# A change to a kernel

A Trainium2 kernel in raw Bass. Each change is traced through the code before it is run; then its result is given, and at the end why.

## The inputs

The reference program's inputs, by name, type and shape:

~~~text
L0_attn_x: float32 [4, 512, 128]
L0_attn_w_qkv: float32 [128, 384]
L0_attn_w_proj: float32 [128, 128]
L0_ffn_Wg: float32 [8, 128, 128]
L0_ffn_Wu: float32 [8, 128, 128]
L0_ffn_Wd: float32 [8, 128, 128]
L0_ffn_Wr: float32 [128, 8]
L0_ffn_temperature: float32 [1]
L1_attn_Wq: float32 [128, 128]
L1_attn_bq: float32 [128]
L1_attn_Wk: float32 [128, 128]
L1_attn_bk: float32 [128]
L1_attn_Wv: float32 [128, 128]
L1_attn_bv: float32 [128]
L1_attn_Wo: float32 [128, 128]
L1_attn_bo: float32 [128]
L1_ffn_router_w: float32 [32, 128]
L1_ffn_router_bias: float32 [32]
L1_ffn_gate_w: float32 [32, 128, 128]
L1_ffn_up_w: float32 [32, 128, 128]
L1_ffn_down_w: float32 [32, 128, 128]
L1_ffn_sgate_w: float32 [512, 128]
L1_ffn_sup_w: float32 [512, 128]
L1_ffn_sdown_w: float32 [128, 512]
~~~

## The kernel

This version passes the check below.

~~~python
import math
from contextlib import ExitStack, contextmanager
import numpy as np
import concourse.bass as bass
from concourse import mybir
F32 = mybir.dt.float32
U32 = mybir.dt.uint32
ALU = mybir.AluOpType
ACT = mybir.ActivationFunctionType
AX = mybir.AxisListType.X
P = 128
class Track:
    def __init__(self, sem, step=1):
        self.sem, self.step = sem, step
        self.base, self.local, self.per_iter, self.i = 0, 0, None, None
    def now(self):
        if self.i is None:
            return self.sem, self.base + self.local
        return self.sem, self.i * self.per_iter + (self.base + self.local)
    def mark(self, instruction):
        instruction.then_inc(self.sem, self.step)
        self.local += self.step
        return self.now()
def need(engine, *values):
    for sem, value in values:
        if not (isinstance(value, int) and value <= 0):
            engine.wait_ge(sem, value)
@contextmanager
def loop(nc, count, marks):
    with nc.Fori(0, count) as i:
        for t, n in marks.items():
            t.base, t.local, t.per_iter, t.i = t.base + t.local, 0, n * t.step, i
        yield i
        wrong = {t.sem.name: t.local // t.step for t, n in marks.items() if t.local != n * t.step}
        assert not wrong, f"marks per iteration: {wrong}"
        for t in marks:
            t.base, t.local, t.i = t.base + count * t.per_iter, 0, None
def build(nc, a, out):
    B, S, D = a["x"].shape
    T = B * S
    NT = T // P
    TB = S // P
    GW = 4 * P
    NG = T // GW
    PE, DVE, SCL, POOL, SP = nc.tensor, nc.vector, nc.scalar, nc.gpsimd, nc.sync
    with ExitStack() as ctx:
        tracks = {}
        def sb(name, shape, dt=F32):
            return ctx.enter_context(nc.sbuf_tensor(name, shape, dt))
        def track(name, step=1):
            if name not in tracks:
                tracks[name] = Track(ctx.enter_context(nc.semaphore(name)), step)
            return tracks[name]
        bank = [ctx.enter_context(nc.psum_tensor(f"bank{n}", [P, 512], F32)) for n in range(8)]
        x = sb("x", [P, NT, D])
        xn = sb("xn", [P, NT, D])
        xnT = sb("xnT", [P, T])
        ident = sb("ident", [P, P])
        ident2 = sb("ident2", [P, 64])
        headmask = sb("headmask", [P, 16])
        blockones = sb("blockones", [P, P])
        iota_e = sb("iota_e", [P, 32])
        stats = sb("stats", [P, NT, 6])
        mv = sb("mv", [P, NT, 2])
        rstd = sb("rstd", [P, NT])
        s_x = track("x_loaded", 16)
        s_w = track("small_loaded", 16)
        s_c = track("const_pool")
        s_cv = track("const_dve")
        xr = a["x"].rearrange("b (t p) d -> p (b t) d", p=P)
        s_x.mark(SP.dma_start(x[:, :, :], xr))
        def load(name, shape, src):
            t = sb(name, shape)
            s_w.mark(SCL.dma_start(t[:], src))
            return t
        Wr0 = load("Wr0", [D, 8], a["Wr"])
        temp = load("temp", [P, 1], a["temp"].rearrange("(o a) -> o a", o=1).broadcast_to([P, 1]))
        wqkv = load("wqkv", [D, 3 * D], a["wqkv"])
        wproj = load("wproj", [D, D], a["wproj"])
        Wr1 = load("Wr1", [D, 32], a["WrT"])
        rbias = load("rbias", [P, 32], a["rbias"].rearrange("(o a) -> o a", o=1).broadcast_to([P, 32]))
        wq1, wk1, wv1, wo1 = (load(n, [D, D], a[n]) for n in ("Wq", "Wk", "Wv", "Wo"))
        bq1, bk1 = (load(n, [D, 1], a[n].rearrange("(d o) -> d o", o=1)) for n in ("bq", "bk"))
        bv1, bo1 = (load(n, [P, D], a[n].rearrange("(o d) -> o d", o=1).broadcast_to([P, D])) for n in ("bv", "bo"))
        s_c.mark(POOL.memset(ident[:, :], 0.0))
        s_c.mark(POOL.memset(ident2[:, :], 0.0))
        s_c.mark(POOL.memset(headmask[:, :], 1.0))
        s_c.mark(POOL.iota(iota_e[:, :], pattern=[[1, 32]], base=0, channel_multiplier=0,
                           allow_small_or_imprecise_dtypes=True))
        need(POOL, s_c.now())
        s_c.mark(POOL.affine_select(out=ident[:, :], in_=ident[:, :], compare_op=ALU.not_equal, fill=1.0,
                                    base=0, pattern=[[-1, P]], channel_multiplier=1))
        for base in (0, -64):
            s_c.mark(POOL.affine_select(out=ident2[:, :], in_=ident2[:, :], compare_op=ALU.not_equal, fill=1.0,
                                        base=base, pattern=[[-1, 64]], channel_multiplier=1))
            need(POOL, s_c.now())
        s_c.mark(POOL.affine_select(out=headmask[:, :], in_=headmask[:, :], compare_op=ALU.is_ge, fill=0.0,
                                    base=0, pattern=[[-8, 16]], channel_multiplier=1))
        need(POOL, s_c.now())
        s_c.mark(POOL.affine_select(out=headmask[:, :], in_=headmask[:, :], compare_op=ALU.is_ge, fill=0.0,
                                    base=7, pattern=[[8, 16]], channel_multiplier=-1))
        mhalf = sb("mhalf", [P, NT])
        s_c.mark(POOL.memset(mhalf[:, :], -0.5))
        s_cv.mark(DVE.memset(blockones[0:64, 0:64], 1.0))
        s_cv.mark(DVE.memset(blockones[0:64, 64:P], 0.0))
        s_cv.mark(DVE.memset(blockones[64:P, 0:64], 0.0))
        s_cv.mark(DVE.memset(blockones[64:P, 64:P], 1.0))
        need(DVE, s_w.now())
        s_cv.mark(DVE.reciprocal(temp[:, 0:1], temp[:, 0:1]))
        for e in (PE, SCL, DVE):
            need(e, s_c.now(), s_cv.now(), s_w.now(), s_x.now())
        need(POOL, s_cv.now(), s_w.now(), s_x.now())
        s_res = track("x_updated")
        rs_pow = track("rstd_pow")
        def inverse_std(n, tr):
            need(POOL, tr.mark(DVE.tensor_scalar(rstd[:, 0:n], mv[:, 0:n, 1], 1e-5, None, ALU.add)))
            need(DVE, rs_pow.mark(POOL.tensor_tensor(rstd[:, 0:n], rstd[:, 0:n], mhalf[:, 0:n], ALU.pow)))
        def layernorm_T():
            chain, norm, tr, ev = track("ln_chain"), track("ln_norm"), track("ln_transposed"), track("ln_evacuated")
            for e in (DVE, PE, SCL):
                need(e, s_res.now())
            for t in range(NT):
                chain.mark(DVE.bn_stats(out=stats[:, t, :], in_=x[:, t, :]))
            need(DVE, chain.now())
            for t in range(NT):
                chain.mark(DVE.bn_aggr(out=mv[:, t, :], in_=stats[:, t, :]))
            need(DVE, chain.now())
            inverse_std(NT, chain)
            for t in range(NT):
                norm.mark(DVE.tensor_scalar(xn[:, t, :], x[:, t, :], mv[:, t, 0:1], rstd[:, t:t + 1],
                                            ALU.subtract, ALU.mult))
                if t % 4 == 3:
                    b = bank[t // 4 % 2]
                    need(PE, norm.now())
                    if t // 4 >= 2:
                        need(PE, freed[t // 4 - 2])
                    else:
                        freed = [] if t == 3 else freed
                    for j in range(4):
                        tt = t - 3 + j
                        last = PE.transpose(b[:, j * P:(j + 1) * P], xn[:, tt, :], ident[:, :])
                    tr.mark(last)
                    need(SCL, tr.now())
                    freed.append(ev.mark(SCL.copy(xnT[:, (t - 3) * P:(t + 1) * P], b[:, :])))
            return ev.now()
        wbuf = [sb(f"wbuf{p}", [P, 3, P]) for p in range(2)]
        sg = [sb(f"sg{p}", [P, GW]) for p in range(2)]
        hT = [sb(f"hT{p}", [P, GW]) for p in range(2)]
        wtab = sb("wtab", [P, NT, 36])
        def expert_loop(E, weights, tag, ready):
            ld = [track(f"expert_load{p}", 16) for p in range(2)]
            gate, up, down = track("expert_gate"), track("expert_up"), track("expert_down")
            silu, hid, acc = track("expert_silu"), track("expert_hidden"), s_res
            psG, psU, psO = bank[0:2], bank[2:4], bank[4:6]
            def load(e, p):
                need(SP, down.now())
                ld[p].mark(SP.dma_start(wbuf[p][:, :, :], weights[bass.ds(e, 1), :, :, :]
                                        .rearrange("o p k n -> p (o k) n")))
            def gate_up(p, g, q, gate_free, up_free, hid_loaded):
                cols = slice(g * GW, (g + 1) * GW)
                need(PE, gate_free, hid_loaded)
                gate.mark(PE.matmul(psG[q][:, :], wbuf[p][:, 0, :], xnT[:, cols], start=True, stop=True))
                need(PE, up_free)
                up.mark(PE.matmul(psU[q][:, :], wbuf[p][:, 1, :], xnT[:, cols], start=True, stop=True))
            def finish(e, p, g, q, gate_at, up_at, sg_free, hT_free, acc_before):
                need(SCL, gate_at, sg_free)
                s = silu.mark(SCL.activation(sg[q][:, :], psG[q][:, :], ACT.Silu))
                need(DVE, s, up_at, hT_free)
                h = hid.mark(DVE.tensor_tensor(hT[q][:, :], sg[q][:, :], psU[q][:, :], ALU.mult))
                need(PE, h, acc_before)
                for j in range(4):
                    last = PE.matmul(psO[q][:, j * P:(j + 1) * P], hT[q][:, j * P:(j + 1) * P],
                                     wbuf[p][:, 2, :], start=True, stop=True)
                d = down.mark(last)
                return d
            def add(e, g, q, d):
                need(DVE, d)
                for j in range(4):
                    t = 4 * g + j
                    last = DVE.scalar_tensor_tensor(out=x[:, t, :], in0=psO[q][:, j * P:(j + 1) * P],
                                                    scalar=wtab[:, t, bass.ds(e, 1)], in1=x[:, t, :],
                                                    op0=ALU.mult, op1=ALU.add)
                return acc.mark(last)
            load(0, 0)
            load(1, 1)
            need(PE, ready)
            need(DVE, *([ready]))
            gate_up(0, 0, 0, (None, 0), (None, 0), ld[0].now())
            def body(i, last_pair):
                G = [gate.now()]
                U = [up.now()]
                SI, HI, AC = [silu.now()], [hid.now()], [acc.now()]
                DN = [down.now()]
                loaded1 = ld[1].now()
                for s in range(8):
                    p, g, q = s // 4, s % 4, s % 2
                    e = i * 2 + p
                    last_step = last_pair and s == 7
                    if not last_step:
                        n = s + 1
                        if n == 4:
                            hl = loaded1
                        elif n == 8:
                            hl = ld[0].now()
                        else:
                            hl = (None, 0)
                        gate_up(0 if n in range(4) or n == 8 else 1, n % 4, n % 2, SI[-1], HI[-1], hl)
                        G.append(gate.now())
                        U.append(up.now())
                    d = finish(e, p, g, q, G[s], U[s], HI[-2] if len(HI) > 1 else HI[0],
                               DN[-2] if len(DN) > 1 else DN[0], AC[-2] if len(AC) > 1 else AC[0])
                    SI.append(silu.now())
                    HI.append(hid.now())
                    DN.append(d)
                    AC.append(add(e, g, q, d))
                    if s in (3, 7) and not last_pair:
                        load(i * 2 + 2 + p, p)
            with loop(nc, E // 2 - 1, {gate: 8, up: 8, down: 8, silu: 8, hid: 8, acc: 8, ld[0]: 1, ld[1]: 1}) as i:
                body(i, False)
            body(E // 2 - 1, True)
        r = {n: sb(f"r_{n}", [P, NT, 32]) for n in ("a", "b", "c", "d")}
        top = sb("top", [P, NT, 8])
        topi = sb("topi", [P, NT, 8], U32)
        topf = sb("topf", [P, NT, 8])
        red = {n: sb(f"red_{n}", [P, NT]) for n in ("a", "b", "c", "d")}
        def chained(tr, engine, instruction):
            v = tr.mark(instruction)
            need(engine, v)
            return v
        def logits(W, E, xT_at, tag):
            pe = track("route_logits")
            need(PE, xT_at)
            for t in range(NT):
                last = PE.matmul(bank[2][:, t * E:(t + 1) * E], xnT[:, t * P:(t + 1) * P], W[:, :],
                                 start=True, stop=True)
            return pe.mark(last)
        def bcast(ap2, n):
            return ap2.unsqueeze(2).broadcast_to([P, NT, n])
        def top_mask(tr, scores, E, k, mask, tmp):
            for t in range(NT):
                v = tr.mark(DVE.max(out=top[:, t, :], in_=scores[:, t, 0:E]))
            need(DVE, v)
            for t in range(NT):
                v = tr.mark(DVE.max_index(out=topi[:, t, :], in_max=top[:, t, :], in_values=scores[:, t, 0:E]))
            need(DVE, v)
            chained(tr, DVE, DVE.tensor_copy(topf[:, :, :], topi[:, :, :]))
            io = iota_e[:, 0:E].unsqueeze(1).broadcast_to([P, NT, E])
            for n in range(k):
                dst = mask if n == 0 else tmp
                chained(tr, DVE, DVE.tensor_tensor(dst[:, :, 0:E], io, bcast(topf[:, :, n], E), ALU.is_equal))
                if n:
                    chained(tr, DVE, DVE.tensor_tensor(mask[:, :, 0:E], mask[:, :, 0:E], tmp[:, :, 0:E], ALU.add))
        def ffn0(tag):
            E = 8
            CENTER, LOWER, UPPER = 1.0 / math.e, 0.5 - math.log(4.0 / 3.0), 0.5
            xT = layernorm_T()
            dv, ac = track(f"route_dve"), track(f"route_act")
            lg = logits(Wr0, E, xT, tag)
            z, inh, w, fb = (r[n][:, :, 0:E] for n in "abcd")
            ps = bank[2][:, 0:NT * E].rearrange("p (t e) -> p t e", e=E)
            need(DVE, lg)
            v = dv.mark(DVE.tensor_scalar(z, ps, temp[:, 0:1], None, ALU.mult))
            need(SCL, v)
            v = ac.mark(SCL.activation(z, z, ACT.Exp, scale=-1.0))
            need(DVE, v)
            c = lambda ins: chained(dv, DVE, ins)
            c(DVE.tensor_scalar(z, z, 1.0, None, ALU.add))
            c(DVE.reciprocal(inh, z))
            c(DVE.tensor_scalar(z, inh, CENTER, None, ALU.subtract))
            c(DVE.tensor_scalar(w, z, -1.0, None, ALU.mult))
            v = c(DVE.tensor_tensor(z, z, w, ALU.max))
            need(SCL, v)
            ac.mark(SCL.activation(w, z, ACT.Exp, scale=-10.0))
            v = ac.mark(SCL.activation(fb, z, ACT.Exp, scale=-1.0 / 0.3))
            need(DVE, v)
            c(DVE.tensor_scalar(z, inh, LOWER, None, ALU.is_ge))
            c(DVE.tensor_tensor(w, w, z, ALU.mult))
            c(DVE.tensor_scalar(z, inh, UPPER, None, ALU.is_le))
            c(DVE.tensor_tensor(w, w, z, ALU.mult))
            c(DVE.tensor_reduce(out=red["a"][:, :], in_=w, axis=AX, op=ALU.add))
            c(DVE.tensor_scalar(red["a"][:, :], red["a"][:, :], 1e-8, None, ALU.is_lt))
            c(DVE.tensor_scalar(red["b"][:, :], red["a"][:, :], -1.0, 1.0, ALU.mult, ALU.add))
            top_mask(dv, r["d"], E, 2, r["a"], r["b"])
            c(DVE.tensor_tensor(fb, fb, z, ALU.mult))
            c(DVE.tensor_reduce(out=red["c"][:, :], in_=fb, axis=AX, op=ALU.add))
            c(DVE.tensor_scalar(red["c"][:, :], red["c"][:, :], 1e-8, None, ALU.max))
            c(DVE.reciprocal(red["c"][:, :], red["c"][:, :]))
            c(DVE.tensor_tensor(red["c"][:, :], red["c"][:, :], red["a"][:, :], ALU.mult))
            c(DVE.tensor_tensor(fb, fb, bcast(red["c"][:, :], E), ALU.mult))
            c(DVE.tensor_tensor(w, w, bcast(red["b"][:, :], E), ALU.mult))
            c(DVE.tensor_tensor(w, w, fb, ALU.add))
            c(DVE.tensor_reduce(out=red["c"][:, :], in_=w, axis=AX, op=ALU.add))
            c(DVE.tensor_scalar(red["c"][:, :], red["c"][:, :], 1e-8, None, ALU.max))
            c(DVE.reciprocal(red["c"][:, :], red["c"][:, :]))
            c(DVE.tensor_scalar(red["c"][:, :], red["c"][:, :], 0.5, None, ALU.mult))
            v = c(DVE.tensor_tensor(wtab[:, :, 0:E], w, bcast(red["c"][:, :], E), ALU.mult))
            expert_loop(E, a["ffn0_w"], tag, v)
        def ffn1(tag):
            E = 32
            xT = layernorm_T()
            dv, ac = track(f"route_dve"), track(f"route_act")
            lg = logits(Wr1, E, xT, tag)
            z, w, sc = (r[n][:, :, :] for n in "abd")
            ps = bank[2][:, 0:NT * E].rearrange("p (t e) -> p t e", e=E)
            need(DVE, lg)
            c = lambda ins: chained(dv, DVE, ins)
            c(DVE.tensor_tensor(z, ps, rbias[:, :].unsqueeze(1).broadcast_to([P, NT, E]), ALU.add))
            c(DVE.tensor_reduce(out=red["a"][:, :], in_=z, axis=AX, op=ALU.max))
            v = c(DVE.tensor_tensor(z, z, bcast(red["a"][:, :], E), ALU.subtract))
            need(SCL, v)
            v = ac.mark(SCL.activation(z, z, ACT.Exp))
            need(DVE, v)
            c(DVE.tensor_reduce(out=red["a"][:, :], in_=z, axis=AX, op=ALU.add))
            c(DVE.reciprocal(red["a"][:, :], red["a"][:, :]))
            c(DVE.tensor_tensor(sc, z, bcast(red["a"][:, :], E), ALU.mult))
            top_mask(dv, r["d"], E, 4, r["a"], r["b"])
            c(DVE.tensor_tensor(sc, sc, z, ALU.mult))
            c(DVE.tensor_reduce(out=red["a"][:, :], in_=sc, axis=AX, op=ALU.add))
            c(DVE.tensor_scalar(red["a"][:, :], red["a"][:, :], 1e-12, None, ALU.max))
            c(DVE.reciprocal(red["a"][:, :], red["a"][:, :]))
            c(DVE.tensor_scalar(red["a"][:, :], red["a"][:, :], 0.5, None, ALU.mult))
            c(DVE.tensor_tensor(wtab[:, :, 0:E], sc, bcast(red["a"][:, :], E), ALU.mult))
            v = c(DVE.memset(wtab[:, :, E:E + 4], 0.5))
            expert_loop(E + 4, a["ffn1_w"], tag, v)
        H, HD, M = 16, 8, 64
        NP2 = H // 2
        R = S // M
        qT, kT, svT = sb("qT", [P, S]), sb("kT", [P, S]), sb("svT", [P, S])
        v_sb = sb("v_sb", [P, TB, D])
        klm, qlm = sb("klm", [P, M]), sb("qlm", [P, M])
        KB, QB = sb("KB", [P, H, M]), sb("QB", [P, H, M])
        E1 = sb("E1", [P, H, M])
        E1T = sb("E1T", [P, NP2, S])
        m1, s1 = sb("m1", [P, H]), sb("s1", [P, TB, H])
        E3 = [sb(f"E3_{p}", [P, S]) for p in range(2)]
        E3T = [sb(f"E3T_{p}", [P, S]) for p in range(2)]
        m3, s3 = sb("m3", [P, NP2]), sb("s3", [P, NP2])
        Kc, Kbd, KTbd = sb("Kc", [P, NP2, M]), sb("Kbd", [P, NP2, P]), sb("KTbd", [P, NP2, P])
        KTc = sb("KTc", [P, NP2, M])
        m2, s2, rden = sb("m2", [P, NP2]), sb("s2", [P, NP2]), sb("rden", [P, NP2])
        Ac, Tc = sb("Ac", [P, NP2, M]), sb("Tc", [P, NP2, M])
        Abd, Pbd = sb("Abd", [P, NP2, P]), sb("Pbd", [P, NP2, P])
        y = sb("y", [P, NP2, HD])
        WB = sb("WB", [P, NP2, 2 * HD])
        sv = sb("sv", [P, TB, D])
        xbT = sb("xbT", [P, S])
        I7, I15, I13 = sb("I7", [P, M]), sb("I15", [P, M]), sb("I13", [P, M])
        def pairs(ap2):
            return ap2.unsqueeze(1).broadcast_to([P, NP2, M])
        def attn0():
            pe, dv, ac = track("a0_pe"), track("a0_dve"), track("a0_act")
            need(SCL, layernorm_T())
            def V(ins):
                return chained(dv, DVE, ins)
            def A(ins):
                return chained(ac, SCL, ins)
            for t in (Kbd, Abd, Pbd):
                V(DVE.memset(t[:, :, :], 0.0))
            V(DVE.memset(WB[:, :, :], 0.0))
            for t, f in ((I7, 7.0), (I15, 15.0), (I13, 3.25)):
                V(DVE.tensor_scalar(t[:, :], ident2[:, :], f, None, ALU.mult))
            def to_blocks(dst, src, n=M):
                V(DVE.tensor_copy(dst[0:64, :, 0:n], src[0:64]))
                return V(DVE.tensor_copy(dst[64:P, :, n:2 * n], src[64:P]))
            def pv(b):
                return b[:, :].rearrange("p (k m) -> p k m", m=M)
            def batch(b):
                need(SCL, pe.now(), dv.now())
                A(SCL.copy(xbT[:, :], xnT[:, bass.ds(b * S, S)]))
                need(PE, ac.now())
                PE.matmul(bank[1][:, :], wqkv[:, 0:D], xbT[:, :], start=True, stop=True)
                PE.matmul(bank[2][:, :], wqkv[:, D:2 * D], xbT[:, :], start=True, stop=True)
                for j in range(TB):
                    last = PE.matmul(bank[3][:, j * P:(j + 1) * P], xbT[:, j * P:(j + 1) * P], wqkv[:, 2 * D:3 * D],
                                     start=True, stop=True)
                need(SCL, pe.mark(last))
                A(SCL.mul(qT[:, :], bank[1][:, :], HD ** -0.5))
                A(SCL.copy(kT[:, :], bank[2][:, :]))
                A(SCL.copy(v_sb[:, :, :], bank[3][:, :].rearrange("p (j d) -> p j d", d=D)))
                need(DVE, ac.now())
                for src, lm, dst in ((qT, qlm, QB), (kT, klm, KB)):
                    V(DVE.tensor_reduce(out=lm[:, :], in_=src[:, :].rearrange("p (m r) -> p m r", r=R), axis=AX, op=ALU.add))
                    V(DVE.tensor_scalar(lm[:, :], lm[:, :], 1.0 / R, None, ALU.mult))
                    V(DVE.tensor_tensor(dst[:, :, :], lm[:, :].unsqueeze(1).broadcast_to([P, H, M]),
                                        headmask[:, :].unsqueeze(2).broadcast_to([P, H, M]), ALU.mult))
                need(PE, dv.now())
                for k in range(NP2):
                    last = PE.matmul(bank[0][:, k * M:(k + 1) * M], QB[:, 2 * k:2 * k + 2, :], klm[:, :], start=True, stop=True)
                need(DVE, pe.mark(last))
                V(DVE.tensor_reduce(out=m2[:, :], in_=pv(bank[0]), axis=AX, op=ALU.max))
                V(DVE.tensor_tensor(Kc[:, :, :], pv(bank[0]), m2[:, :].unsqueeze(2).broadcast_to([P, NP2, M]), ALU.subtract))
                need(SCL, dv.now())
                A(SCL.activation(Kc[:, :, :], Kc[:, :, :], ACT.Exp))
                need(DVE, ac.now())
                V(DVE.tensor_reduce(out=s2[:, :], in_=Kc[:, :, :], axis=AX, op=ALU.add))
                V(DVE.reciprocal(s2[:, :], s2[:, :]))
                V(DVE.tensor_tensor(Kc[:, :, :], Kc[:, :, :], s2[:, :].unsqueeze(2).broadcast_to([P, NP2, M]), ALU.mult))
                to_blocks(Kbd, Kc)
                need(PE, dv.now(), ac.now())
                PE.matmul(bank[0][:, :], blockones[:, :], Kc[:, :, :], start=True, stop=True)
                for k in range(NP2):
                    last = PE.transpose(bank[1 + k // 4][:, k % 4 * P:(k % 4 + 1) * P], Kbd[:, k, :], ident[:, :])
                need(DVE, pe.mark(last))
                V(DVE.tensor_reduce(out=rden[:, :], in_=pv(bank[0]), axis=AX, op=ALU.max))
                V(DVE.reciprocal(rden[:, :], rden[:, :]))
                for h in range(2):
                    V(DVE.tensor_copy(KTbd[:, 4 * h:4 * h + 4, :], bank[1 + h][:, :].rearrange("p (k m) -> p k m", m=P)))
                V(DVE.tensor_copy(KTc[0:64, :, :], KTbd[0:64, :, 0:64]))
                V(DVE.tensor_copy(KTc[64:P, :, :], KTbd[64:P, :, 64:P]))
                need(PE, dv.now())
                for k in range(NP2):
                    last = PE.matmul(bank[0][:, k * M:(k + 1) * M], KTbd[:, k, :], KTc[:, k, :], start=True, stop=True)
                need(DVE, pe.mark(last))
                V(DVE.tensor_tensor(Ac[:, :, :], pv(bank[0]), rden[:, :].unsqueeze(2).broadcast_to([P, NP2, M]), ALU.mult))
                for k in range(NP2):
                    q = k % 2
                    need(PE, dv.now(), ac.now())
                    need(DVE, pe.mark(PE.matmul(bank[2][:, :], QB[:, 2 * k:2 * k + 2, :], kT[:, :], start=True, stop=True)))
                    V(DVE.tensor_reduce(out=m3[:, k:k + 1], in_=bank[2][:, :], axis=AX, op=ALU.max, negate=True))
                    need(SCL, dv.now())
                    A(SCL.activation(E3[q][:, :], bank[2][:, :], ACT.Exp, bias=m3[:, k:k + 1], accum_out=s3[:, k:k + 1]))
                    need(PE, ac.now())
                    for j in range(TB):
                        last = PE.transpose(bank[3][:, j * P:(j + 1) * P], E3[q][:, j * P:(j + 1) * P], ident[:, :])
                    need(SCL, pe.mark(last))
                    A(SCL.copy(E3T[q][:, :], bank[3][:, :]))
                    need(PE, ac.now())
                    for j in range(TB):
                        last = PE.matmul(bank[4][:, k * 16:(k + 1) * 16], E3T[q][:, j * P:(j + 1) * P],
                                         v_sb[:, j, k * 16:(k + 1) * 16], start=(j == 0), stop=(j == TB - 1))
                    pe.mark(last)
                need(DVE, pe.now(), ac.now())
                V(DVE.reciprocal(s3[:, :], s3[:, :]))
                kv = bank[4][:, 0:P].rearrange("p (k d) -> p k d", d=2 * HD)
                for h in range(2):
                    rows = slice(64 * h, 64 * h + 64)
                    V(DVE.tensor_tensor(y[rows, :, :], kv[rows, :, HD * h:HD * h + HD],
                                        s3[rows, :].unsqueeze(2).broadcast_to([64, NP2, HD]), ALU.mult))
                for n in range(6):
                    to_blocks(Abd, Ac)
                    V(DVE.scalar_tensor_tensor(out=Tc[:, :, :], in0=Ac[:, :, :], scalar=-1.0, in1=pairs(I7[:, :]),
                                               op0=ALU.mult, op1=ALU.add))
                    for c, diag in ((-1.0, I15), (-0.25, I13)):
                        need(PE, dv.now())
                        for k in range(NP2):
                            last = PE.matmul(bank[0][:, k * M:(k + 1) * M], Abd[:, k, :], Tc[:, k, :], start=True, stop=True)
                        need(DVE, pe.mark(last))
                        V(DVE.scalar_tensor_tensor(out=Tc[:, :, :], in0=pv(bank[0]), scalar=c, in1=pairs(diag[:, :]),
                                                   op0=ALU.mult, op1=ALU.add))
                    to_blocks(Pbd, Tc)
                    need(PE, dv.now())
                    for k in range(NP2):
                        last = PE.matmul(bank[1][:, k * HD:(k + 1) * HD], Pbd[:, k, :], y[:, k, :], start=True, stop=True)
                    if n < 5:
                        for k in range(NP2):
                            last = PE.matmul(bank[0][:, k * M:(k + 1) * M], Abd[:, k, :], Tc[:, k, :], start=True, stop=True)
                    need(DVE, pe.mark(last))
                    V(DVE.tensor_copy(y[:, :, :], bank[1][:, 0:64].rearrange("p (k d) -> p k d", d=HD)))
                    if n < 5:
                        V(DVE.tensor_copy(Ac[:, :, :], pv(bank[0])))
                need(PE, dv.now())
                for k in range(NP2):
                    last = PE.matmul(bank[1][:, k * HD:(k + 1) * HD], Kbd[:, k, :], y[:, k, :], start=True, stop=True)
                need(DVE, pe.mark(last))
                kv = bank[1][:, 0:64].rearrange("p (k d) -> p k d", d=HD)
                for h in range(2):
                    rows = slice(64 * h, 64 * h + 64)
                    V(DVE.tensor_tensor(WB[rows, :, HD * h:HD * h + HD], kv[rows, :, :],
                                        rden[rows, :].unsqueeze(2).broadcast_to([64, NP2, HD]), ALU.mult))
                for j in range(TB):
                    need(PE, dv.now(), ac.now())
                    for h in range(2):
                        last = PE.matmul(bank[2 + h][:, :], qT[:, j * P:(j + 1) * P], KB[:, 8 * h:8 * h + 8, :], start=True, stop=True)
                    need(DVE, pe.mark(last))
                    for h in range(2):
                        hs = slice(8 * h, 8 * h + 8)
                        V(DVE.tensor_reduce(out=m1[:, hs], in_=pv(bank[2 + h]), axis=AX, op=ALU.max))
                        V(DVE.tensor_tensor(E1[:, hs, :], pv(bank[2 + h]), m1[:, hs].unsqueeze(2).broadcast_to([P, 8, M]), ALU.subtract))
                    need(SCL, dv.now())
                    A(SCL.activation(E1[:, :, :], E1[:, :, :], ACT.Exp))
                    need(DVE, ac.now())
                    V(DVE.tensor_reduce(out=s1[:, j, :], in_=E1[:, :, :], axis=AX, op=ALU.add))
                    need(PE, dv.now(), ac.now())
                    for h in range(2):
                        for k in range(4):
                            last = PE.transpose(bank[4 + h][:, k * P:(k + 1) * P], E1[:, 2 * (4 * h + k):2 * (4 * h + k) + 2, :], ident[:, :])
                    need(SCL, pe.mark(last))
                    for h in range(2):
                        A(SCL.copy(E1T[:, 4 * h:4 * h + 4, j * P:(j + 1) * P], bank[4 + h][:, :].rearrange("p (k t) -> p k t", t=P)))
                V(DVE.reciprocal(s1[:, :, :], s1[:, :, :]))
                need(PE, dv.now(), ac.now())
                for j in range(TB):
                    for k in range(NP2):
                        last = PE.matmul(bank[0][:, j * P + k * 16:j * P + (k + 1) * 16], E1T[:, k, j * P:(j + 1) * P], WB[:, k, :],
                                         start=True, stop=True)
                need(DVE, pe.mark(last))
                V(DVE.tensor_tensor(sv[:, :, :].rearrange("p j (h d) -> p (j h) d", d=HD),
                                    bank[0][:, :].rearrange("p (g d) -> p g d", d=HD),
                                    s1[:, :, :].rearrange("p j h -> p (j h)").unsqueeze(2).broadcast_to([P, TB * H, HD]), ALU.mult))
                need(PE, dv.now())
                for j in range(TB):
                    last = PE.transpose(bank[1][:, j * P:(j + 1) * P], sv[:, j, :], ident[:, :])
                need(SCL, pe.mark(last))
                A(SCL.copy(svT[:, :], bank[1][:, :]))
                need(PE, ac.now())
                for j in range(TB):
                    last = PE.matmul(bank[2][:, j * P:(j + 1) * P], svT[:, j * P:(j + 1) * P], wproj[:, :], start=True, stop=True)
                need(DVE, pe.mark(last))
                xs = x[:, bass.ds(b * TB, TB), :]
                dv.mark(DVE.tensor_tensor(xs, bank[2][:, :].rearrange("p (j d) -> p j d", d=D), xs, ALU.add))
                need(DVE, dv.now())
            marks = CNT["attn0"]
            with loop(nc, B, {pe: marks[0], dv: marks[1], ac: marks[2]}) as b:
                batch(b)
            return dv.now(), ac.now(), pe.now()
        NW = 2 * S // P - 1
        vw = sb("vw", [P, NW, D])
        Ew = [sb(f"Ew{p}", [P, P]) for p in range(2)]
        EwT = [sb(f"EwT{p}", [P, P]) for p in range(2)]
        mw, sw = sb("mw", [P, NW]), sb("sw", [P, NW])
        def attn1():
            pe, dv, ac = track("a1_pe"), track("a1_dve"), track("a1_act")
            need(SCL, layernorm_T())
            SC = 1.0 / math.sqrt(8.0)
            def V(ins):
                return chained(dv, DVE, ins)
            def A(ins):
                return chained(ac, SCL, ins)
            def batch(b):
                need(SCL, pe.now(), dv.now())
                A(SCL.copy(xbT[:, :], xnT[:, bass.ds(b * S, S)]))
                need(PE, ac.now())
                PE.matmul(bank[1][:, :], wq1[:, :], xbT[:, :], start=True, stop=True)
                PE.matmul(bank[2][:, :], wk1[:, :], xbT[:, :], start=True, stop=True)
                for w in range(NW):
                    last = PE.matmul(bank[3 + w // 4][:, w % 4 * P:(w % 4 + 1) * P], xbT[:, w * 64:w * 64 + P], wv1[:, :],
                                     start=True, stop=True)
                need(SCL, pe.mark(last))
                need(DVE, pe.now())
                A(SCL.activation(qT[:, :], bank[1][:, :], ACT.Identity, bias=bq1[:, 0:1]))
                A(SCL.activation(kT[:, :], bank[2][:, :], ACT.Identity, bias=bk1[:, 0:1]))
                for g, n in ((0, 4), (1, NW - 4)):
                    V(DVE.tensor_tensor(vw[:, 4 * g:4 * g + n, :], bank[3 + g][:, 0:n * P].rearrange("p (w d) -> p w d", d=D),
                                        bv1[:, :].unsqueeze(1).broadcast_to([P, n, D]), ALU.add))
                for n, w in enumerate([0, 2, 4, 6, 1, 3, 5]):
                    q = n % 2
                    win = slice(w * 64, w * 64 + P)
                    need(PE, dv.now(), ac.now())
                    need(DVE, pe.mark(PE.matmul(bank[6][:, 0:P], qT[:, win], kT[:, win], start=True, stop=True)))
                    V(DVE.tensor_reduce(out=mw[:, w:w + 1], in_=bank[6][:, 0:P], axis=AX, op=ALU.max))
                    V(DVE.tensor_scalar(mw[:, w:w + 1], mw[:, w:w + 1], -SC, None, ALU.mult))
                    need(SCL, dv.now())
                    A(SCL.activation(Ew[q][:, :], bank[6][:, 0:P], ACT.Exp, bias=mw[:, w:w + 1], scale=SC, accum_out=sw[:, w:w + 1]))
                    need(DVE, ac.now())
                    V(DVE.reciprocal(sw[:, w:w + 1], sw[:, w:w + 1]))
                    V(DVE.tensor_scalar(Ew[q][:, :], Ew[q][:, :], sw[:, w:w + 1], None, ALU.mult))
                    need(PE, dv.now())
                    need(SCL, pe.mark(PE.transpose(bank[0][:, 0:P], Ew[q][:, :], ident[:, :])))
                    A(SCL.copy(EwT[q][:, :], bank[0][:, 0:P]))
                    need(PE, ac.now())
                    pe.mark(PE.matmul(bank[7][:, win], vw[:, w, :], EwT[q][:, :], start=(n == 0), stop=(n == NW - 1),
                                      skip_group_check=True))
                need(SCL, pe.now())
                A(SCL.copy(svT[:, 0:64], bank[7][:, 0:64]))
                A(SCL.mul(svT[:, 64:S - 64], bank[7][:, 64:S - 64], 0.5))
                A(SCL.copy(svT[:, S - 64:S], bank[7][:, S - 64:S]))
                need(PE, ac.now())
                for j in range(TB):
                    last = PE.matmul(bank[1][:, j * P:(j + 1) * P], svT[:, j * P:(j + 1) * P], wo1[:, :], start=True, stop=True)
                need(DVE, pe.mark(last))
                xs = x[:, bass.ds(b * TB, TB), :]
                V(DVE.tensor_tensor(xs, bank[1][:, :].rearrange("p (j d) -> p j d", d=D), xs, ALU.add))
                V(DVE.tensor_tensor(xs, xs, bo1[:, :].unsqueeze(1).broadcast_to([P, TB, D]), ALU.add))
            marks = CNT["attn1"]
            with loop(nc, B, {pe: marks[0], dv: marks[1], ac: marks[2]}) as b:
                batch(b)
            return dv.now(), ac.now(), pe.now()
        ffn0("f0a")
        attn0()
        ffn0("f0b")
        ffn1("f1a")
        attn1()
        ffn1("f1b")
        s_out = track("stored", 16)
        need(SP, s_res.now())
        s_out.mark(SP.dma_start(out.rearrange("b (t p) d -> p (b t) d", p=P), x[:, :, :]))
        need(SP, s_out.now())
CNT = {"attn0": (58, 109, 34), "attn1": (23, 32, 20)}
_X = "x wqkv wproj Wr temp WrT rbias Wq Wk Wv Wo bq bk bv bo ffn0_w ffn1_w".split()
def kernel(**inputs):
    import numpy as _np
    import concourse.bacc as _bacc
    from concourse import mybir as _mybir
    from concourse.bass_utils import run_bass_kernel_spmd as _run
    i = {k: _np.asarray(v) for k, v in inputs.items()}
    t = lambda w: w.transpose(0, 2, 1)
    rows = lambda w: w.reshape(4, P, w.shape[1])
    g0, u0, d0 = (i[f"L0_ffn_{n}"] for n in ("Wg", "Wu", "Wd"))
    g1 = _np.concatenate([t(i["L1_ffn_gate_w"]), t(rows(i["L1_ffn_sgate_w"]))])
    u1 = _np.concatenate([t(i["L1_ffn_up_w"]), t(rows(i["L1_ffn_sup_w"]))])
    d1 = _np.concatenate([t(i["L1_ffn_down_w"]), i["L1_ffn_sdown_w"].T.reshape(4, P, P)])
    a = {
        "x": i["L0_attn_x"], "wqkv": i["L0_attn_w_qkv"], "wproj": i["L0_attn_w_proj"],
        "Wr": i["L0_ffn_Wr"], "temp": i["L0_ffn_temperature"],
        "WrT": i["L1_ffn_router_w"].T, "rbias": i["L1_ffn_router_bias"],
        "Wq": i["L1_attn_Wq"], "Wk": i["L1_attn_Wk"], "Wv": i["L1_attn_Wv"], "Wo": i["L1_attn_Wo"],
        "bq": i["L1_attn_bq"], "bk": i["L1_attn_bk"], "bv": i["L1_attn_bv"], "bo": i["L1_attn_bo"],
        "ffn0_w": _np.stack([g0, u0, d0], axis=2),
        "ffn1_w": _np.stack([g1, u1, d1], axis=2),
    }
    nc = _bacc.Bacc("TRN2", target_bir_lowering=False, num_devices=1)
    arrays, aps = {}, {}
    for name in _X:
        v = _np.ascontiguousarray(a[name])
        arrays[f"in_{name}"] = v
        aps[name] = nc.dram_tensor(f"in_{name}", v.shape, _mybir.dt.from_np(v.dtype), kind="ExternalInput").ap()
    out = nc.dram_tensor("out", a["x"].shape, _mybir.dt.float32, kind="ExternalOutput").ap()
    build(nc, aps, out)
    return _run(nc, [arrays], core_ids=[0]).results[0]["out"]
~~~

## The check

Each version is built for the chip and then run in the instruction-level simulator with its race detector on. The run must end, and the outputs must be finite and agree with the reference within bounds. A version can fail by a data race, a semaphore race, a deadlock, NaN or inf, wrong values, a read of memory that it has not written, or a refusal by the build. The simulator fills memory that was never written with NaN and refuses most reads of bytes that still belong to an earlier tile.

## Change 1, to the kernel above

~~~diff
--- before.py
+++ after.py
@@ -50,6 +50,8 @@
         def track(name, step=1):
             if name not in tracks:
                 tracks[name] = Track(ctx.enter_context(nc.semaphore(name)), step)
+                SP.sem_inc(tracks[name].sem, step)
+                tracks[name].local = step
             return tracks[name]
         bank = [ctx.enter_context(nc.psum_tensor(f"bank{n}", [P, 512], F32)) for n in range(8)]
         x = sb("x", [P, NT, D])
~~~

### Trace

1. One hunk, in `track()`. On first creation of a name, `SP.sem_inc(tracks[name].sem, step)` is issued on the sync engine and `tracks[name].local = step`. It touches every semaphore made by `track`: compute ones by 1, and `x_loaded`, `small_loaded`, `expert_load0/1`, `stored` by 16. No buffer, bank, shape or index changes.

2. Do the counts still agree? `mark` adds `step` to `local`, so each later value is one step higher, matched by SP's increment. `x_loaded`: SP adds 16, the DMA adds 16, `s_x.now()` is 32. `loop` folds `t.base + t.local` into `base` and then sets `local` to 0, so its assertion still sees only marks made in the body. Tracks are created before their `with loop`, so `CNT` (58, 109, 34) and (23, 32, 20) stand. This closes.

3. Could SP block and never issue an increment? SP's first wait in the program is `need(SP, down.now())` in `load(0, 0)`, now value 1. SP issued that increment itself when `down` was created, a few instructions earlier. `a0_pe` and its fellows come after the first expert loop. The last loads there wait on `down` marks that PE makes from data already loaded, so SP gets past them. No cycle appears.

4. Are the constant-stage waits sound? `s_c` after three memsets and the iota is 1 + 4 = 5, and Pool stops at `need(POOL, s_c.now())` having issued exactly four. So 5 needs SP's increment and all four of Pool's. The later Pool waits ask 7+1 = 8 after three more marks and 9 after the next affine; the marks run 6, 7 (wait 7), 8 (wait 8), 9 (wait 9), 10, 11, so the figures to use are 7, 8 and 9, correcting the "8 after three" just written. Each is a wait for everything issued. `s_cv` is awaited at 1 + 5 = 6 and `small_loaded` at its whole total. These waits are determinate in count, though SP's increment and the engines' increments come from unordered streams.

5. The DMA semaphores stand at 16 or are being raised when their first DMA is issued. The Trainium skill (DMA: Bandwidth & Descriptors) says a DMA semaphore must be 0 at first DMA use. `small_loaded` is the sharpest case: SP increments it while SCL issues the DMAs, with nothing between the two. All its waits are for the total, so no wait is met short here; whether a build check rejects the nonzero start cannot be read from the printed lines.

6. What about a wait below the final total, where the producer runs ahead? In `layernorm_T`, SP increments `ln_norm` once. DVE executes `norm.mark(DVE.tensor_scalar(xn[:, t, :], ...))` for t = 0, 1, 2, 3, and at t = 3 `need(PE, norm.now())` asks for 1 + 4 = 5. DVE has no wait on PE there and goes on to t = 4, its fifth mark.
So 5 can be SP + four DVE marks, or five DVE marks with SP's still pending.

7. Does any earlier wait order SP's `ln_norm` increment before DVE's marks? DVE waits `s_res.now()` = 1, which SP issues before `rstd_pow`, `ln_chain` and `ln_norm`. DVE's `need(DVE, chain.now())` = 1 + NT proves only that SP reached the `ln_chain` increment. `ln_norm` follows it on SP, and DVE waits for nothing later from SP. The Trainium skill (Architecture) says engines run in parallel and synchronize only through semaphores. So the suspicion holds: the wait at 5 can be met by different sets of increments.

8. Does it corrupt data? With five DVE marks, xn[0..3] is still written, so values stay right; and SP usually runs early. The same shape recurs on `ln_transposed`: SCL waits for 2, and PE can make its t = 7 mark before SCL has read bank 0. Two PE marks with no SP one also meet it. `expert_gate` and `expert_up` are similar: SCL's wait for the first gate is 2, while PE issues step 1's gate after waiting `silu` at 1. That `silu` wait does order SP's earlier gate increment, because SP created `gate`, `up`, `down`, then `silu`; this one closes.

9. Is the instruction legal? A sequencer-only semaphore increment on SP fits the skill's account of SyncE as barriers and semaphore plumbing. No allocation grows.

10. Ranking: values, counts and progress all hold, so wrong values and a hang are unlikely. The unordered SP increment on shared semaphores is present on every schedule as a missing order, met first in the setup semaphores as unordered increments and certainly at `ln_norm`'s wait for 5. The forecast is a semaphore race, with a build refusal the lesser alternative.

Verdict before the run: it fails with a semaphore race (chance of passing: 17 in 100).

### Result

The version failed with a semaphore race.

~~~text
SemaphoreRace: PE (I-161) waits for semaphore $107 ln_norm >= 5, which can be met by SP (I-112) (incremented it to 1), DVE (I-156) (incremented it to 2), DVE (I-157) (incremented it to 3), DVE (I-158) (incremented it to 4), DVE (I-159) (incremented it to 5) and also by DVE (I-156) (incremented it to 2), DVE (I-157) (incremented it to 3), DVE (I-158) (incremented it to 4), DVE (I-159) (incremented it to 5), DVE (I-167) (incremented it to 6), DVE (I-168) (incremented it to 7), DVE (I-169) (incremented it to 8), DVE (I-170) (incremented it to 9), DVE (I-178) (incremented it to 10), DVE (I-179) (incremented it to 11), DVE (I-180) (incremented it to 12), DVE (I-181) (incremented it to 13), DVE (I-190) (incremented it to 14), DVE (I-191) (incremented it to 15), DVE (I-192) (incremented it to 16), DVE (I-193) (incremented it to 17): on hardware the wait may pass after either.
~~~

## Trying a fix

Steps 6 and 7 found this fault: PE (I-161) waits for ln_norm >= 5, met by SP (I-112) plus DVE (I-156) to (I-159), or by DVE marks through I-193 without SP. A repair must order SP's increment before every mark; waiting at creation covers `ln_transposed` and all tracks.

~~~diff
--- before.py
+++ after.py
@@ -53,4 +53,6 @@
                 SP.sem_inc(tracks[name].sem, step)
                 tracks[name].local = step
+                for e in (PE, DVE, SCL, POOL, SP):
+                    need(e, tracks[name].now())
             return tracks[name]
         bank = [ctx.enter_context(nc.psum_tensor(f"bank{n}", [P, 512], F32)) for n in range(8)]
~~~

Each engine passes a wait for `step` before it can mark the new track, so SP's increment precedes all marks, DMA completions included, and later waits count one fixed set. Marks left uncounted by the new waits come after the SP increment they count. A cycle is the new risk, but SP's earlier load waits need only earlier work. Nonzero DMA semaphores could still meet a refusal; no mark total changes. Chance of passing: 86 in 100.

The patched version passed the check.

The run confirms that the `ln_norm` wait and its relatives pass with SP's increment kept; the patched version was not run on a chip. "A repair must order SP's increment before every mark" is too strong: before DVE's fifth mark is enough for the wait at 5. Making all five engines wait is more order than needed, since the marking engine alone would do, and it gives up running ahead of SP at each creation.

## Why change 1 failed

The rule is that an increment left out of a wait's count is safe when it is ordered after the wait, or after the increments that the wait counted. Before the change DVE alone incremented `ln_norm`, so its program order put the fifth mark after the four that PE counted.

By the code, a chip would not be harmed by this wait: a late SP increment only makes PE wait for a fifth mark, when xn 0 to 3 are already marked.

The trace in hindsight. Steps 6 and 7 decided it.

Step 10's "met first in the setup semaphores" holds only in that the increments there are unordered. No wait there races, since step 4's own counts (5, 7, 8, 9 and 6) need every increment issued.

Step 8's second race, `ln_transposed` at 2, was not reported; in the patched version PE waits for 1 there before its first mark, which closes it.

Step 5's build-refusal doubt is settled: the failing version reached the race check, and the patched version passed. The patched version still has `x_loaded`, `small_loaded`, `expert_load0`, `expert_load1` and `stored` at 16 when their first DMA is issued, against the DMA page's rule of 0 at first use, so its chip side stays open.

To carry over. When a change adds an increment from another engine to a semaphore, check at each wait whether the original producer can run ahead and reach the value without it. Where the wait counts the added increment, look for an earlier wait or a barrier that orders it before those of the producer's marks that the wait does not count and that are not ordered after the wait.
